# A change to a kernel

A Trainium2 kernel in raw Bass. Each change is traced through the code before it is run; then its result is given, and at the end why.

## The inputs

From the reference program:

~~~python
kernel_name = 'mk_conv_attn_hybrid_d4_conv_nchw256_r4_72a9dc'
~~~

The reference program's inputs, by name, type and shape:

~~~text
x: float32 [4, 64, 16, 16]
L0_conv_Wq: float32 [8, 64]
L0_conv_bq: float32 [8]
L0_conv_Wk: float32 [8, 64]
L0_conv_bk: float32 [8]
L0_conv_Wv: float32 [64, 64]
L0_conv_bv: float32 [64]
L0_conv_gamma: float32 [1]
L1_conv_gn_w: float32 [64]
L1_conv_gn_b: float32 [64]
L1_conv_w_in: float32 [64, 64]
L1_conv_w_dw: float32 [32, 1, 3, 3]
L1_conv_row_wd: float32 [32, 32]
L1_conv_row_bd: float32 [32]
L1_conv_row_wv: float32 [32, 32]
L1_conv_row_bv: float32 [32]
L1_conv_col_wd: float32 [32, 32]
L1_conv_col_bd: float32 [32]
L1_conv_col_wv: float32 [32, 32]
L1_conv_col_bv: float32 [32]
L1_conv_w_out: float32 [64, 32]
L2_attn_W: float32 [64, 64]
L2_ffn_W_gat: float32 [64, 16]
L2_ffn_att_src: float32 [4, 4]
L2_ffn_att_dst: float32 [4, 4]
L2_ffn_b_gat: float32 [16]
L2_ffn_ln_gamma: float32 [16]
L2_ffn_ln_beta: float32 [16]
L2_ffn_W1: float32 [4, 64, 128]
L2_ffn_b1: float32 [4, 128]
L2_ffn_W2: float32 [4, 128, 64]
L2_ffn_b2: float32 [4, 64]
L2_ffn_edge_index: int32 [2, 262144]
L3_attn_w_qkv: float32 [192, 64]
L3_attn_w_proj: float32 [64, 64]
L3_attn_b_proj: float32 [64]
L3_attn_rel_bias: float32 [31]
L3_ffn_gate_w: float32 [64, 16]
L3_ffn_gate_b: float32 [16]
L3_ffn_w1: float32 [16, 64, 128]
L3_ffn_w2: float32 [16, 64, 128]
L3_ffn_w3: float32 [16, 128, 64]
~~~

## The kernel

This version passes the check below. Parts that the changes do not touch are left out, as marked.

~~~python
import math
from contextlib import ExitStack
import concourse.bass as bass
from concourse import mybir
ALU = mybir.AluOpType
ACT = mybir.ActivationFunctionType
AX = mybir.AxisListType
F32 = mybir.dt.float32
F16 = mybir.dt.float16
F32R = mybir.dt.float32r
BF16 = mybir.dt.bfloat16
I32 = mybir.dt.int32
RMAX = bass.bass_isa.ReduceOp.max
P = 128
B, C, HW = 4, 64, 16
NB = HW * HW
M = B * NB
T = M // P
HALF = M // 2
# ... lines 20 to 23 left out
HEADS, NEXP, HID = 4, 4, 128
# ... lines 25 to 30 left out
BLOCK, PER_BLOCK = 64, 8
# ... lines 32 to 35 left out
BINS = 32
# ... lines 37 to 45 left out
BIG = 1e30
WS, AH, AD = 16, 8, 8
KEYS, AG, QUADS = 32, 4, 4
VW = AG * AD + AG
QKV = 7 * C
FE = 16
EPS = 1e-5
# ... lines 53 to 58 stand in the diff
           ("same_quad", P, P), ("sel_hist", P, BINS), ("steps", P, STEPS), ("node", P, T)]
PARTS_B = [("w_attn", C, C), ("triu", C, C), ("w_gat", C, GD),
# ... lines 61 to 67 stand in the diff
def columns(parts):
    at, out = 0, {}
    for name, rows, n in parts:
        out[name] = (rows, at, n)
        at += n
    return out
def build(nc, x, edges, wa, wb, wc, wd, out):
    with ExitStack() as ctx:
        def sb(name, shape, dt=F32):
            return ctx.enter_context(nc.sbuf_tensor(name, shape, dt))
        made = {}
        def S(name):
            if name not in made:
                made[name] = ctx.enter_context(nc.semaphore(name))
            return made[name]
        WA, WB = (sb(n, [P, width(p)]) for n, p in (("WA", PARTS_A), ("WB", PARTS_B)))
# ... lines 84 to 86 left out
        def places(*tensors):
            with ExitStack() as lot:
                return [lot.enter_context(nc.sbuf_tensor(name, [P, n], dt)) for name, n, dt in tensors]
# ... lines 90 to 95 left out
        key = sb("key", [P, EC + CC])
        kept = key[:, EC:]
        place = {}
        for t, p in ((WA, PARTS_A), (WB, PARTS_B), (WC, PARTS_C)):
            for name, (rows, at, n) in columns(p).items():
                place[name] = t[0:rows, at:at + n]
        def W(name):
            return place[name]
        ident = W("ident")
        ps = ctx.enter_context(nc.psum_tensor("ps", [P, 8, 512], F32))
        X0 = sb("X0", [C + 1, M])
        x1 = sb("x1", [C, M])
        tok = sb("tok", [P, T, C])
        nrm = sb("nrm", [P, T, C])
# ... lines 110 to 117 stand in the diff
        small = sb("small", [P, 1024])
        ones = sb("ones", [P, P])
        mean64 = sb("mean64", [C, C])
        halfneg = sb("halfneg", [P, T])
        iota_h = sb("iota_h", [P, M], F16)
        zeros_h = sb("zeros_h", [P, 512], BF16)
        iota_i = CT[:, 0, :].bitcast(I32)
        def of_shared(a, n, dt=F32):
            return shared[:, a:a + n].bitcast(dt) if dt != F32 else shared[:, a:a + n]
        compi, srcc, dig, dlo = (of_shared(k * CC, CC, I32) for k in range(4))
# ... lines 128 to 134 stand in the diff
        def part(a, n, rows=P):
            return big[0:rows, a:a + n]
        def onehot_hist():
            n = BINS * CC // 2
            return [z.bitcast(BF16).rearrange("p (g q) -> p g q", q=4 * BINS) for z in (CTw[:, 0:n], part(SLOTS * M // 2, n))]
        def same_dst(k, s):
            at0 = sum(SLOTS - 1 - j for j in range(k)) * P
            return part(0, SLOTS * M // 2).bitcast(BF16)[:, at0:at0 + (SLOTS - 1 - k) * P], (s - k - 1) * P
        def src_turned():
            return part(0, SLOTS * M // 2).bitcast(BF16).rearrange("p (b n) -> p b n", b=T)
        def src_hot():
            return part(0, SLOTS * M // 2).bitcast(BF16).rearrange("p (s m) -> p s m", s=SLOTS)
        def dst_hot():
            return part(SLOTS * M // 2, SLOTS * M // 2).bitcast(BF16).rearrange("p (s m) -> p s m", s=SLOTS)
# ... lines 149 to 180 left out
        def q3():
            return part(0, HALF)
# ... lines 183 to 186 left out
        def vx():
# ... lines 188 to 194 left out
        def scores_psum(r):
            b, c = 4 + 2 * (r // 2), (r % 2) * 2 * P
            return ps[:, b:b + 2, c:c + 2 * P].rearrange("p a (x k) -> p a x k", k=KEYS)
        def values_psum(u, g):
            return ps[32 * u:32 * u + 32, 0, :].rearrange("p (i a g d) -> p i a g d", i=T, a=2, g=AG)[:, :, :, g, :]
        def own_values(u, g):
            return vx()[32 * g:32 * g + 32, u:T * QUADS:QUADS, :, g * AD:(g + 1) * AD]
        def nrm2():
            return part(8704, T * P).rearrange("p (i c) -> p i c", i=T)
        def fsil(n):
            return part((n % 3) * 512, 512)
        def fhid(n):
            return part(20992 + (n % DEEP) * 512, 512)
        def fhid_r(n, k):
            return FH[:, (2 * (n % DEEP) + k) * 512:(2 * (n % DEEP) + k + 1) * 512]
        def fungated(n):
# ... lines 211 to 216 stand in the diff
            s = (e - BY_PE // 2) % GATE_SLOTS
            return shared[:, M * (s + 1):M * (s + 2)] if s < 3 else L1[:, M * (s - 3):M * (s - 2)]
        def gate_transfer(k):
            if k < 2:
                e, h = BY_PE // 2, slice(k * HALF, (k + 1) * HALF)
            else:
                e, h = BY_PE // 2 + k - 1, slice(0, M)
            return e, h, S("gates_in_odd" if k % 2 else "gates_in_even"), 16 * (k // 2 + 1)
        def v_psum(n):
            return bank(2 * (n % 3))
        def u_psum(n):
            return bank(2 * (n % 3) + 1)
        def lower_rows(h):
            return part(18944 + h * HALF, HALF, C)
        def tokens_r():
            return NR[:, :]
        def tokens_hi():
            return NH[:, :]
# ... lines 235 to 238 left out
        def fw_part(k):
            if k == 2:
                three = fw3_raw().rearrange("p (e n) -> p e n", e=FE)
                return three, FW3[:, :, 0, :], FW3[:, :, 1, :]
            c = slice((k - (k > 2)) * M, (k - (k > 2) + 1) * M)
            return fw12_raw()[:, c], FW12[:, 0, c], FW12[:, 1, c]
        def fdiff():
            return part(23040, P)
        def fexp():
            return part(23168, P)
        def gt(a, n):
            return gtmp[:, a:a + n]
# ... lines 251 to 254 left out
        def cut(a, n, rows=P):
            return small[0:rows, a:a + n]
        nmax, ssum, rsum = cut(0, 8), cut(8, 8), cut(16, 8)
        st6, mv = cut(24, 48), cut(72, 16)
        vareps, rstd = cut(88, 8), cut(96, 8)
# ... lines 260 to 310 left out
            def link(ins):
                count[0] += 1
                ins.then_inc(S(name), 1)
                eng.wait_ge(S(name), count[0])
                return ins
            return link
        def bank(b, n=512, rows=P):
            return ps[0:rows, b, 0:n]
        def bank2(b, rows=P):
            return ps[0:rows, b:b + 2, :].rearrange("p a n -> p (a n)")
# ... lines 321 to 324 left out
        def _(sp):
# ... lines 326 to 335 left out
            sp.dma_start(fw12_raw(), wd[:, 0:2 * FE * HID]).then_inc(S("wd_in"), 16)
            sp.dma_start(fw3_raw(), wd[:, 2 * FE * HID:]).then_inc(S("wd_in"), 16)
# ... lines 338 to 340 left out
            for k in range(FE - BY_PE // 2 + 1):
                e, c, landed, _ = gate_transfer(k)
# ... lines 343 to 346 left out
                sp.dma_start(gate_slot(e)[:, c], gate_rows[e:e + 1, c].to_broadcast([P, c.stop - c.start])).then_inc(landed, 16)
            for h in range(2):
                sp.wait_ge(S("out_ready"), h + 1)
                sp.dma_start(out[2 * h:2 * h + 2].rearrange("b c n -> c b n"),
                             x1[:, h * HALF:(h + 1) * HALF].rearrange("c (b n) -> c b n", b=2)).then_inc(S("written"), 16)
            sp.wait_ge(S("written"), 48)
        @block.gpsimd
        def _(pool):
# ... lines 355 to 365 left out
            def inv_sqrt(n, rows, cols):
                pool.wait_ge(S("vareps"), n)
                nc.gpsimd.tensor_tensor(rstd[0:rows, 0:cols], vareps[0:rows, 0:cols], halfneg[0:rows, 0:cols],
                                        ALU.pow).then_inc(S("rstd"), 1)
# ... lines 370 to 376 left out
            with pool.If(more > 0):
                pool.wait_ge(S("keys_counted"), 1)
                nc.gpsimd.partition_all_reduce(restall, rest, P, RMAX).then_inc(S("left_max"), 1)
                for n in range(HEADS * T):
                    pool.wait_ge(S("general_logits"), n + 1)
                    nc.gpsimd.tensor_tensor(general_row(6), euler.to_broadcast([P, M]), general_row(5),
# ... lines 383 to 385 left out
            pool.wait_ge(S("nrm2"), 1)
            nc.gpsimd.memset(vx(), 0.0).then_inc(S("vx"), 1)
            pool.wait_ge(S("vx"), 1)
# ... lines 389 to 396 stand in the diff
                return nc.gpsimd.tensor_tensor(lo, full, hi.bitcast(F32), ALU.subtract)
            for n in range(2 * FE):
                pool.wait_ge(S("fhid_hi"), n + 1)
                if n >= DEEP:
# ... lines 401 to 404 left out
        def _(pe):
# ... lines 406 to 424 left out
            def keep_warm(mm, n, b=7):
                for _ in range(n):
                    mm(bank(b), zeros_h[:, 0:P], zeros_h[:, 0:512], start=True, stop=True)
# ... lines 428 to 510 left out
            mm(ps[0:C, 4, 0:B], mean64[:, :], mv[0:C, 0:2 * B:2], start=True, stop=True).then_inc(S("gn_mean"), 1)
# ... lines 512 to 603 left out
            with pe.If(more > 0):
# ... lines 605 to 607 left out
                with pe.Fori(0, further) as r:
                    pe.wait_ge(S("more_onehot"), r + 1)
                    for n in range(2 * T):
                        pe.wait_ge(S("more_sb"), r * (2 * T) + (n if n >= 2 else 1))
                        for s in range(SLOTS):
                            last = mm(bank(6 + n % 2), dst_hot()[:, s, (n // 2) * P:(n // 2 + 1) * P],
                                      src_hot()[:, s, (n % 2) * HALF:(n % 2 + 1) * HALF], start=s == 0, stop=s == SLOTS - 1)
                        last.then_inc(S("more_psum"), 1)
                pe.wait_ge(S("more_sb"), further * (2 * T) + 1)
                for n in range(HEADS * (1 + NEXP)):
                    h, k = n // (1 + NEXP), n % (1 + NEXP)
                    if n >= 2:
                        pe.wait_ge(S("general_row"), n - 1)
                    for b in range(T):
                        c = b * 2 * HEADS + h if k == 0 else b * GD + h * NEXP + k - 1
                        column = (asd if k == 0 else h_sb)[:, c:c + 1]
# ... lines 624 to 634 stand in the diff
            for b in range(4):
                mm(bank(4 + b), W("eye_quads")[32 * b:32 * b + 32, :], wbias()[32 * b:32 * b + 32, :].unsqueeze(1).to_broadcast([32, 16, KEYS]),
                   start=True, stop=False, skip_group_check=True)
            pe.wait_ge(S("nrm2"), 1)
            for h in range(2):
                for i in range(4 * h, 4 * h + 4):
                    last = nc.tensor.transpose(ps[:, h, (i % 4) * P:(i % 4 + 1) * P], nrm2()[:, i, :], ident)
                last.then_inc(S("turned_tokens"), 1)
            keep_warm(mm, 5, 2)
# ... lines 644 to 660 left out
            def window_scores(pe, mm, h):
                for i in range(4):
                    for u in range(QUADS):
                        for a in range(2):
                            rows = slice(C * h + 32 * a, C * h + 32 * a + 32)
                            n = i * P + 32 * u
                            last = mm(ps[32 * u:32 * u + 32, 4 + 2 * h + a, i * P:(i + 1) * P], q3()[rows, n:n + KEYS],
                                      k3()[rows, i * QUADS + u].rearrange("p g k -> p (g k)"), start=False, stop=True,
                                      skip_group_check=True)
                last.then_inc(S("s_psum"), 1)
            def window_turn(pe, r):
                pe.wait_ge(S("below_max"), r + 1)
                if r == 3:
                    pe.wait_ge(S("pT"), 1)
                for q in range(4):
                    last = nc.tensor.transpose(ps[:, (1, 2, 3, 1)[r], q * P:(q + 1) * P], near()[:, r, q // 2, q % 2], ident)
# ... lines 677 to 684 stand in the diff
                        c = ((i % 4) * 2 + a) * VW
                        for u in range(QUADS):
# ... lines 687 to 695 stand in the diff
            window_turn(pe, 1)
            window_values(pe, mm, 0)
            window_turn(pe, 2)
            window_turn(pe, 3)
            window_values(pe, mm, 1)
            for h in range(2):
                pe.wait_ge(S("o3_sb"), h + 1)
                for i in range(4 * h, 4 * h + 4):
                    last = nc.tensor.transpose(ps[0:C, 5 + h, (i % 4) * P:(i % 4 + 1) * P], nrm[:, i, :], ident)
                last.then_inc(S("o3T_psum"), 1)
            for h in range(2):
                pe.wait_ge(S("o3T_sb"), h + 1)
                for i in range(4 * h, 4 * h + 4):
# ... lines 709 to 724 stand in the diff
                    pe.wait_ge(S("fw_lo"), (1, 2, 4, 5)[e // 4])
                if n >= 3:
                    pe.wait_ge(S("fhid_u"), n - 2)
                if n >= 3 + BY_PE:
                    pe.wait_ge(S("fgated"), n - 2)
                for k in range(2):
                    for l in range(2):
                        c = (2 * e + k) * HID
                        last = mm((v_psum, u_psum)[k](n), FW12[:, l, c:c + HID], tokens_r()[:, h * HALF:(h + 1) * HALF],
                                  start=l == 0, stop=l == 1)
# ... lines 735 to 744 stand in the diff
            last.then_inc(S("gatesT_psum"), 1)
            pe.wait_ge(S("selr"), 1)
            pe.wait_ge(S("gatesT"), 2)
            for n in range(2 * FE):
                if n == 2:
                    pe.wait_ge(S("gate_lines"), 2)
                if n >= 2:
                    f_hidden(pe, mm, n)
                if n == LAG:
                    pe.wait_ge(S("fw_lo"), 3)
# ... lines 755 to 757 left out
                if n < BY_PE:
                    if n >= 2:
                        pe.wait_ge(S("fgated"), n - 1)
                    mm(bank(6 + n % 2), selr[:, n // 2:n // 2 + 1].to_broadcast([P, P]),
                       GT[:, (n % 2) * HALF:(n % 2 + 1) * HALF], start=True, stop=True).then_inc(S("gate_rows"), 1)
# ... lines 763 to 765 left out
        def _(act):
# ... lines 767 to 775 left out
            def edge_row_out(act, n):
                act.wait_ge(S("edge_rows"), n + 1)
                c = (n % 4) * 4 * P
                nc.scalar.copy(edge_row(n // 4)[:, c:c + 4 * P], bank(6 + n % 2)).then_inc(S("edge_rows_sb"), 1)
# ... lines 780 to 784 left out
            def found_out(act, half):
                act.wait_ge(S("found_psum"), half + 1)
                n = SLOTS // 2 * SPLIT
                nc.scalar.copy(h_found()[:, half * n:(half + 1) * n], ps[:, 3 + half, 0:n]).then_inc(S("found"), 1)
# ... lines 789 to 792 left out
            def expert_gelu(act, e):
                act.wait_ge(S("hid_psum"), e + 1)
                fn(hid(e), bank2(6 * (e % 2)), ACT.Gelu, bias=W("b1")[:, e:e + 1]).then_inc(S("hid"), 1)
            act.wait_ge(S("qk_psum"), 1)
            nc.scalar.copy(qs[:, :], bank2(0, C8)).then_inc(S("q_sb"), 1)
            act.wait_ge(S("v_psum"), 1)
            nc.scalar.copy(vT[:, :, :].rearrange("p i c -> p (i c)"), bank(4)).then_inc(S("v_sb"), 1)
# ... lines 800 to 803 left out
            for b in (1, 3):
                act.wait_ge(S("attnT"), b + 1)
                act.wait_ge(S("attnT_sb"), b)
                nc.scalar.copy(atT[:, b].rearrange("p u n -> p (u n)"), bank(b)).then_inc(S("attnT_sb"), 1)
# ... lines 808 to 826 left out
            nc.scalar.copy(Z, ps[0:PIX, 0:B, 256:256 + C]).then_inc(S("z_sb"), 1)
            act.wait_ge(S("nrmT_psum"), 1)
            nc.scalar.copy(nrmT[0:C, :], bank2(0, C)).then_inc(S("nrmT_sb"), 1)
            ranks_wide(act, 0, SLOTS // 2)
            act.wait_ge(S("nrmT_psum"), 2)
            nc.scalar.copy(nrmT[0:C, :], bank2(0, C)).then_inc(S("nrmT_sb"), 1)
# ... lines 833 to 840 left out
            for e in range(NEXP):
                act.wait_ge(S("expert_psum"), e + 1)
                nc.scalar.copy(expert(e), bank(e)).then_inc(S("expert_sb"), 1)
# ... lines 844 to 846 left out
            nc.scalar.copy(WQr[:, 0:QKV], WC[:, 0:QKV]).then_inc(S("wqkv_hi"), 1)
            for h in range(2):
                c = slice(h * HALF, (h + 1) * HALF)
# ... lines 850 to 890 stand in the diff
                    act.wait_ge(S("f_psum"), n - DEEP + 1)
                nc.scalar.copy(fhid_r(n, 0), fhid(n)).then_inc(S("fhid_hi"), 1)
            def silu(n):
# ... lines 894 to 900 left out
            act.wait_ge(S("gt_zero"), 1)
            nc.scalar.copy(GT[0:3 * FE, 0:HALF], bank(4, rows=3 * FE)).then_inc(S("gatesT"), 1)
            nc.scalar.copy(gate_lines()[:, 0:HALF], ps[4 * FE:5 * FE, 4, :]).then_inc(S("gate_lines"), 1)
# ... lines 904 to 908 left out
            for h in range(2):
                act.wait_ge(S("f_psum"), 2 * FE - 1 + h)
                nc.scalar.copy(lower_rows(h), ps[C:P, 6 + h, :]).then_inc(S("lower_rows"), 1)
        @block.vector
        def _(dve):
# ... lines 914 to 969 left out
            def l0():
# ... lines 971 to 992 left out
                for b in (0, 2):
# ... lines 994 to 996 left out
                    V.tensor_copy(atT[:, b].rearrange("p u n -> p (u n)"), bank(b)).then_inc(S("attnT_sb"), 1)
# ... lines 998 to 1003 left out
                for h in range(2):
                    dve.wait_ge(S("l0_out"), h + 1)
                    V.scalar_tensor_tensor(out=x1[:, h * HALF:(h + 1) * HALF], in0=bank(h, rows=C), scalar=W("gamma"),
                                           in1=X0[0:C, h * HALF:(h + 1) * HALF], op0=ALU.mult,
                                           op1=ALU.add).then_inc(S("x1"), 1)
            def l1():
                dve.wait_ge(S("wa_in"), 16)
                link(V.tensor_scalar(later, iota_h[:, 0:P], W("node")[:, 0:1], None, ALU.is_gt))
                dve.wait_ge(S("x1"), 2)
# ... lines 1013 to 1029 left out
                V.tensor_tensor(gdc, gdc, mv[0:C, 1:2 * B:2], ALU.add).then_inc(S("gn_dev"), 1)
                edges(12)
                dve.wait_ge(S("gn_var"), 1)
                V.tensor_scalar(vareps[0:C, 0:B], ps[0:C, 4, 8:8 + B], EPS, None, ALU.add).then_inc(S("vareps"), 1)
                dve.wait_ge(S("rstd"), 1)
# ... lines 1035 to 1044 left out
                V.tensor_scalar(nbd, W("b_seq"), -1.0, None, ALU.mult).then_inc(S("nbd"), 1)
# ... lines 1046 to 1087 left out
                link(V.tensor_copy(tok[:, :, :].rearrange("p i c -> p (i c)"), bank(4)))
            def layer_norm(n, dup=False):
                for i in range(T):
                    last = V.bn_stats(st6[:, i * 6:i * 6 + 6], tok[:, i, :])
                link(last)
                for i in range(T):
                    last = V.bn_aggr(mv[:, 2 * i:2 * i + 2], st6[:, i * 6:i * 6 + 6])
                link(last)
                V.tensor_scalar(vareps, mv[:, 1:2 * T:2], EPS, None, ALU.add).then_inc(S("vareps"), 1)
                link(V.tensor_tensor(centred[:, :, :], tok[:, :, :], mv[:, 0:2 * T:2].unsqueeze(2).to_broadcast([P, T, C]),
                                     ALU.subtract))
                if n == 5:
                    dve.wait_ge(S("wc_in"), 16)
# ... lines 1101 to 1108 stand in the diff
                    link(V.tensor_tensor(nrm2()[:, :, 0:C], centred[:, :, :], rs, ALU.mult))
                    ins = V.tensor_copy(nrm2()[:, :, C:2 * C], nrm2()[:, :, 0:C])
                else:
                    ins = V.tensor_tensor(nrm[:, :, :], centred[:, :, :], rs, ALU.mult)
                ins.then_inc(S("nrm2" if dup else "nrm"), 1)
            def l2_attention():
                layer_norm(2)
                dve.wait_ge(S("wb_in"), 16)
                link(V.tensor_tensor(Wm, W("w_attn"), W("triu"), ALU.mult))
# ... lines 1118 to 1125 left out
                tv = tok[:, :, :].rearrange("p i c -> p (i c)")
                V.tensor_tensor(tv, bank(4), tv, ALU.add).then_inc(S("t2"), 1)
# ... lines 1128 to 1135 left out
            def edge_blocks(step):
# ... lines 1137 to 1139 left out
                for b in range(NBL):
                    piece = key[:, b * BLOCK:(b + 1) * BLOCK]
                    most = comp[:, b * PER_BLOCK:(b + 1) * PER_BLOCK]
# ... lines 1143 to 1156 left out
            def slot_ranks():
                dve.wait_ge(S("ranks"), 1)
                link(V.tensor_copy(rank, ps[:, 7, 0:SLOTS]))
                V.tensor_tensor(rank_hot.rearrange("p (s k) -> p s k", s=SLOTS), rank.unsqueeze(2).to_broadcast([P, SLOTS, RANKS]),
                                iota_h[:, 0:RANKS].unsqueeze(1).to_broadcast([P, SLOTS, RANKS]), ALU.is_equal).then_inc(S("rank_hot"), 1)
# ... lines 1162 to 1183 left out
            def general_path(more):
                with dve.If(more > 0):
                    V.tensor_copy(key[:, EC:], keptall)
                    V.match_replace(key[:, 0:EC], comp[:, CC - LATE:], key[:, 0:EC], -1.0).then_inc(S("groups_steps"), 1)
# ... lines 1188 to 1192 left out
                    V.tensor_reduce(rest, big[:, 0:EC + CC], AX.X, ALU.add).then_inc(S("keys_counted"), 1)
                    dve.wait_ge(S("left_max"), 2)
                    V.tensor_scalar(groups[:, :], restall[0:1, :], 1.0, float(SLOTS - 1), ALU.max, ALU.add).then_inc(S("groups_steps"), 1)
# ... lines 1196 to 1206 left out
                    with dve.Fori(0, further) as r:
# ... lines 1208 to 1222 left out
                        for n in range(2 * T):
                            dve.wait_ge(S("more_psum"), r * (2 * T) + (n + 1))
                            piece = counts()[:, n // 2, (n % 2) * HALF:(n % 2 + 1) * HALF]
                            V.tensor_tensor(piece, bank(6 + n % 2), piece, ALU.add).then_inc(S("more_sb"), 1)
# ... lines 1227 to 1229 left out
            def general_attention():
# ... lines 1231 to 1234 left out
                for h in range(HEADS):
                    for k in range(1 + NEXP):
                        n = h * (1 + NEXP) + k
                        dve.wait_ge(S("general_row_psum"), n + 1)
                        V.tensor_copy(general_row(k), bank2(2 * (n % 2))).then_inc(S("general_row"), 1)
                    dve.wait_ge(S("general_row"), (h + 1) * (1 + NEXP))
                    for i in range(T):
# ... lines 1242 to 1248 left out
                        V.tensor_scalar(zed, zed, rest2, -80.0, ALU.subtract, ALU.max).then_inc(S("general_logits"), 1)
# ... lines 1250 to 1256 left out
            def graph_projections():
# ... lines 1258 to 1267 left out
                V.tensor_tensor(h_split()[:, :, 2, :], hr, h_split()[:, :, 1, :], ALU.subtract).then_inc(S("h_split"), 1)
# ... lines 1269 to 1273 left out
                V.tensor_reduce(asd, prod.rearrange("p (r k) -> p r k", k=NEXP), AX.X, ALU.add).then_inc(S("asd"), 1)
# ... lines 1275 to 1298 left out
            def graph_attention():
# ... lines 1300 to 1316 left out
                for m, (i0, i1) in enumerate(LOTS):
# ... lines 1318 to 1333 left out
                    most = top[:, i0 * HEADS:i1 * HEADS].rearrange("p (i h) -> p i h", i=lot)
                    link(V.tensor_reduce(most, every.rearrange("p i k h -> p i h k"), AX.X, ALU.max))
                    V.tensor_tensor(every, every, most.unsqueeze(2).to_broadcast([P, lot, ENTRIES, HEADS]),
                                    ALU.subtract).then_inc(S("below_top"), 1)
# ... lines 1338 to 1364 left out
                V.tensor_scalar(vareps, mv3[:, 1:2 * T:2], EPS, None, ALU.add).then_inc(S("vareps"), 1)
                link(V.tensor_tensor(g3, g3, mv3[:, 0:2 * T:2].unsqueeze(2).to_broadcast([P, T, GD]), ALU.subtract))
                dve.wait_ge(S("rstd"), 4)
# ... lines 1368 to 1372 left out
                m1, m2, oh1, oh2 = gt(192, 8), gt(200, 8), gt(208, 32), gt(240, 32)
                top2(sc, NEXP, m1, m2, oh1, oh2, gt(272, 32), gt(304, 8))
                V.tensor_tensor(gat_d(), m2, m1, ALU.subtract).then_inc(S("topd2"), 1)
                dve.wait_ge(S("gexp"), 1)
                g1, g2 = gt(328, 8), gt(336, 8)
# ... lines 1378 to 1380 left out
                gates = gt(344, 32)
# ... lines 1382 to 1389 left out
                tv = tok[:, :, :].rearrange("p i c -> p (i c)")
                V.tensor_tensor(tv, tv, prod[:, 0:HALF], ALU.add).then_inc(S("t3"), 1)
                dve.wait_ge(S("t3"), 1)
            def top2(vals, n, m1, m2, oh1, oh2, tmp, w):
                def by(z):
                    return z.rearrange("p (i k) -> p i k", i=T)
                def each(z):
                    return z.unsqueeze(2).to_broadcast([P, T, n])
                order = W("order")[:, 0:n].unsqueeze(1).to_broadcast([P, T, n])
                for m, oh in ((m1, oh1), (m2, oh2)):
                    link(V.tensor_reduce(m, by(vals), AX.X, ALU.max))
                    link(V.tensor_tensor(by(oh), by(vals), each(m), ALU.is_equal))
                    link(V.tensor_tensor(by(oh), by(oh), order, ALU.mult))
                    link(V.tensor_reduce(w, by(oh), AX.X, ALU.max))
                    link(V.tensor_tensor(by(oh), by(oh), each(w), ALU.is_equal))
                    if m is m1:
                        link(V.scalar_tensor_tensor(out=tmp, in0=oh, scalar=-BIG, in1=vals, op0=ALU.mult, op1=ALU.add))
                        vals = tmp
            def mix(gates, n, g1, g2, oh1, oh2):
                def by(z):
                    return z.rearrange("p (i k) -> p i k", i=T)
# ... lines 1411 to 1420 stand in the diff
                dve.wait_ge(S("wqkv_hi"), 1)
                V.tensor_tensor(WQr[:, QKV:2 * QKV], WC[:, 0:QKV], WQr[:, 0:QKV].bitcast(F32), ALU.subtract).then_inc(S("wqkv_lo"), 1)
                for h in range(2):
                    c = slice(h * HALF, (h + 1) * HALF)
                    dve.wait_ge(S("turned_tokens"), h + 1)
                    if h == 0:
                        V.tensor_copy(tokens_r()[0:C, c], bank(h, rows=C))
# ... lines 1428 to 1445 stand in the diff
                    link(V.tensor_reduce(negmax, scores_psum(r), AX.X, ALU.max, negate=True))
                    V.tensor_tensor(near()[:, r].rearrange("p a i (g k) -> p a (i g) k", k=KEYS), scores_psum(r),
                                    negmax.unsqueeze(3).to_broadcast([P, 2, 8, KEYS]), ALU.add).then_inc(S("below_max"), 1)
                for r in range(T // 2):
                    below_max(r)
                for h in range(2):
                    dve.wait_ge(S("weighted_psum"), h + 1)
                    o = ps[:, 4 * h, 0:8 * VW].rearrange("p (n c) -> p n c", n=8)
                    rd = gt(64 + 32 * h, 32).rearrange("p (n g) -> p n g", n=8)
                    link(V.reciprocal(rd, o[:, :, AG * AD:]))
# ... lines 1456 to 1498 stand in the diff
                        dve.wait_ge(S("gate_rows"), n + 1)
                    else:
                        dve.wait_ge(S("fsil"), n + 1)
# ... lines 1502 to 1504 left out
                    V.tensor_tensor(fhid(n), bank(6 + n % 2) if n < BY_PE else v_psum(n), fungated(n), ALU.mult).then_inc(S("fgated"), 1)
# ... lines 1506 to 1523 left out
                dve.wait_ge(S("gt_zero"), 1)
                V.tensor_copy(GT[0:3 * FE, HALF:M], bank(5, rows=3 * FE)).then_inc(S("gatesT"), 1)
                V.tensor_copy(gate_lines()[:, HALF:M], ps[4 * FE:5 * FE, 5, :]).then_inc(S("gate_lines"), 1)
# ... lines 1527 to 1547 left out
    for name, (rows, at, n) in columns(parts).items():
        out[0:rows, at:at + n] = pieces[name].reshape(rows, n)
    return out
def layouts(v):
    import numpy as np
    f = np.float32
    def rows(w, b):
        return np.concatenate([w.T, b[None, :]], 0)
    def down(a, n):
        return np.concatenate([a] * n, 0)
# ... lines 1558 to 1573 left out
    window_bias = np.where(same, v["L3_attn_rel_bias"][key[None, :] % WS - pos[:, None] % WS + WS - 1], f(0.0))
    window_mask = np.where(same, f(0.0), f(-BIG))
# ... lines 1576 to 1591 left out
    a = {
# ... lines 1593 to 1596 left out
        "w_seq": np.concatenate([diagonal(v["L1_conv_" + n]) for n in ("row_wd", "row_wv", "col_wd", "col_wv")], 1),
        "b_seq": down(np.stack([v["L1_conv_" + n] for n in ("row_bd", "row_bv", "col_bd", "col_bv")], 1), B),
        "w_out": down(v["L1_conv_w_out"].T, B), "upsample": upsample,
        "same_quad": np.tile(np.eye(4, dtype=f), (BINS, BINS)), "sel_hist": np.repeat(tiled_bins, 4, 0),
        "steps": down(0.5 - np.arange(BINS - STEPS, BINS, dtype=f)[None, :], P),
        "node": np.arange(M, dtype=f).reshape(T, P).T,
    }
    b = {
        "w_attn": v["L2_attn_W"], "triu": np.triu(np.ones((C, C), f), 1), "w_gat": v["L2_ffn_W_gat"],
        "att_row": down(np.concatenate([v["L2_ffn_att_src"].reshape(1, GD), v["L2_ffn_att_dst"].reshape(1, GD)], 1), P),
        "b_gat": down(v["L2_ffn_b_gat"][None, :], P), "ln_gamma": down(v["L2_ffn_ln_gamma"][None, :], P),
        "ln_beta": down(v["L2_ffn_ln_beta"][None, :], P), "order": down(FE - np.arange(FE, dtype=f)[None, :], P),
        "w1": v["L2_ffn_W1"].transpose(1, 0, 2), "b1": v["L2_ffn_b1"].T, "w2": v["L2_ffn_W2"].transpose(1, 0, 2),
        "b2": v["L2_ffn_b2"],
    }
# ... lines 1612 to 1618 stand in the diff
    d = {
        "fw12": down(np.stack([v["L3_ffn_w1"].transpose(1, 0, 2), v["L3_ffn_w2"].transpose(1, 0, 2)], 2).reshape(C, -1), 2),
        "fw3": v["L3_ffn_w3"].transpose(1, 0, 2),
    }
    return packed(PARTS_A, a), packed(PARTS_B, b), packed(PARTS_C, c), packed(PARTS_D, d)
def kernel(**inputs):
    import numpy as np
    import concourse.bacc as bacc
    from concourse.bass_utils import run_bass_kernel_spmd
    v = {name: np.asarray(a) for name, a in inputs.items()}
# ... lines 1629 to 1636 left out
~~~

## The check

Each version is built for the chip and then run in the instruction-level simulator with its race detector on. The run must end, and the outputs must be finite and agree with the reference within bounds. A version can fail by a data race, a semaphore race, a deadlock, NaN or inf, wrong values, a read of memory that it has not written, or a refusal by the build. The simulator fills memory that was never written with NaN and refuses most reads of bytes that still belong to an earlier tile. The race detector takes semaphore waits and drains, with what follows from them, as order. Queue order serves between TensorE's matmuls and transposes, except in the row-tile case below; on another engine it does not order a compute instruction's write after an earlier compute instruction's read, whatever the distance. It also counts as data races, when nothing orders them, two engines on one PSUM bank and 32-partition quadrant, reads included; two matmuls from different row tiles of one tiling mode into one bank and quadrant; and two Pool instructions in which different Q7 cores both read or both write the same 16 partitions, the cores being counted from each operand's start partition. A wait on an engine's compute instruction covers its earlier compute instructions. Most reads of SBUF or PSUM bytes last written under another tensor's name are refused, padding included.

## Change 1, to the kernel above

~~~diff
--- before.py
+++ after.py
@@ -53,6 +53,7 @@
 BY_PE = 4
 LAG, DEEP = 5, 6
 GATE_SLOTS = 5
+FAR = 3e38
 PARTS_A = [("ident", P, P), ("wqk", C + 1, 32 + C8), ("wv", C + 1, C), ("gamma", C, 1),
            ("gn_w", C, 1), ("gn_b", C, 1), ("w_in", C, 2 * INNER), ("w_dw", P, 9),
            ("w_seq", P, 4 * P), ("b_seq", P, 4), ("w_out", P, C), ("upsample", PIX, NB),
@@ -61,7 +62,7 @@
            ("att_row", P, 2 * GD), ("b_gat", P, GD), ("ln_gamma", P, GD), ("ln_beta", P, GD),
            ("order", P, FE), ("w1", C, NEXP * HID), ("b1", HID, NEXP), ("w2", HID, NEXP * C), ("b2", 1, NEXP * C)]
 PARTS_C = [("wq_pad", P, 3 * C), ("wk_pad", P, 3 * C), ("wv3", P, C), ("w_proj", C + 1, C),
-           ("window_bias", P, KEYS), ("window_mask", P, KEYS), ("gate", C + 1, FE), ("sel_gate", P, FE), ("own_row", P, AG), ("eye_quads", P, P)]
+           ("window_bias", P, KEYS), ("window_mask", P, KEYS), ("gate", C, FE), ("gate_bias", P, FE), ("sel_gate", P, FE), ("own_row", P, AG), ("eye_quads", P, P)]
 PARTS_D = [("fw12", P, 2 * FE * HID), ("fw3", HID, FE * C)]
 def width(parts):
     return sum(n for _, _, n in parts)
@@ -110,8 +111,8 @@
         centred = sb("centred", [P, T, C])
         nrmT = sb("nrmT", [C + 1, M])
         vT = nrm
-        _, FH, NR, NH, _, WQr, _, GT = places(("pad_f", 1536, F32), ("FHr", 6144, F32R), ("N4r", M, F32R), ("N4h", M, F32R),
-                               ("pad_g", 1024, F32), ("WQr", 2 * QKV, F32R), ("pad_h", 4096 - 2 * QKV, F32), ("GTr", M, F32R))
+        _, FH, NR, NH, _, WQr, _, GT, _, GH = places(("pad_f", 1536, F32), ("FHr", 6144, F32R), ("N4r", M, F32R), ("N4h", M, F32R),
+                               ("pad_g", 1024, F32), ("WQr", 2 * QKV, F32R), ("pad_h", 4096 - 2 * QKV, F32), ("GTr", M, F32R), ("pad_i", 2560, F32), ("GHr", T * 5 * FE, F32R))
         big = sb("big", [P, 96 * 256], F32)
         at = CT[:, 3:5, :].rearrange("p a n -> p (a n)").rearrange("p (i m) -> p i m", i=T)
         atT = CT[:, 5:7, :].rearrange("p a n -> p (a n)").rearrange("p (b u n) -> p b u n", b=B, u=2)
@@ -128,7 +129,6 @@
         far, hi16, lo16 = (of_shared(4 * CC + k * CC // 2, CC // 2, BF16) for k in range(3))
         comp, keptall = of_shared(6 * CC, CC), of_shared(7 * CC, CC)
         gtmp = sb("gtmp", [P, 640])
-        gates_hi = sb("gates_hi", [P, T * FE], F32R)
         selr = sb("selr", [P, FE], F32R)
         gate_rows = nc.dram_tensor("gate_rows", (FE, M), F32, kind="Internal").ap()
         block = ctx.enter_context(nc.Block())
@@ -211,6 +211,8 @@
             return part(16896 + (n % 3) * 512, 512)
         def gates80():
             return part(18432, T * 5 * FE).rearrange("p (i k) -> p i k", i=T)
+        def gates80_r():
+            return GH[:, :].rearrange("p (i k) -> p i k", i=T)
         def gate_lines():
             return big[4 * FE:5 * FE, 12288:12288 + M]
         def gate_slot(e):
@@ -389,8 +391,19 @@
             for g in range(AG):
                 last = nc.gpsimd.memset(vx()[32 * g:32 * g + 32, :, :, AG * AD + g], 1.0)
             last.then_inc(S("vx"), 1)
+            pool.wait_ge(S("vx"), 2)
+            def weights_lo(k):
+                raw, hi, lo = fw_part(k)
+                pool.wait_ge(S("fw_hi"), k + 1)
+                if k > 0:
+                    pool.wait_ge(S("fw_lo"), k)
+                nc.gpsimd.tensor_tensor(lo, raw, hi.bitcast(F32), ALU.subtract).then_inc(S("fw_lo"), 1)
+            for k in range(5):
+                weights_lo(k)
+            pool.wait_ge(S("fw_lo"), 5)
             pool.wait_ge(S("weighted_psum"), 2)
             nc.gpsimd.memset(GT[:, :].bitcast(F32), 0.0).then_inc(S("gt_zero"), 1)
+            pool.wait_ge(S("gt_zero"), 1)
             nc.gpsimd.memset(gates80(), 0.0).then_inc(S("gt_zero"), 1)
             inv_sqrt(6, P, T)
             def rest_of(lo, full, hi):
@@ -624,11 +637,6 @@
                         last = mm(ps[:, 2 * (n % 2) + b // 4, (b % 4) * P:(b % 4 + 1) * P], column.to_broadcast([P, P]), ident,
                                   start=True, stop=True)
                     last.then_inc(S("general_row_psum"), 1)
-            def transpose_twice(n, norm):
-                pe.wait_ge(S("nrm2"), norm)
-                for i in range(T):
-                    last = nc.tensor.transpose(ps[:, i // 4, (i % 4) * P:(i % 4 + 1) * P], nrm2()[:, i, :], ident)
-                last.then_inc(S("twice_psum"), 1)
             pe.wait_ge(S("t3"), 1)
             keep_warm(mm, 10)
             pe.wait_ge(S("wbias"), 1)
@@ -677,8 +685,7 @@
                 last.then_inc(S("sT_psum"), 1)
             def window_values(pe, mm, h):
                 if h == 0:
-                    pe.wait_ge(S("v3_sb"), 1)
-                    pe.wait_ge(S("v3_half"), 1)
+                    pe.wait_ge(S("v3_sb"), 2)
                 pe.wait_ge(S("pT"), 2 * h + 2)
                 for i in range(4 * h, 4 * h + 4):
                     for a in range(2):
@@ -687,9 +694,7 @@
                             last = mm(ps[32 * u:32 * u + 32, 4 * h, c:c + VW], pT()[:, i // 2, a, i % 2, 32 * u:32 * u + 32],
                                       vx()[:, QUADS * i + u, a, :], start=True, stop=True)
                 last.then_inc(S("weighted_psum"), 1)
-            pe.wait_ge(S("q3_sb"), 1)
-            pe.wait_ge(S("k3_sb"), 1)
-            pe.wait_ge(S("k3_half"), 1)
+            pe.wait_ge(S("qk3_sb"), 2)
             window_scores(pe, mm, 0)
             window_scores(pe, mm, 1)
             window_turn(pe, 0)
@@ -709,16 +714,28 @@
                     last = mm(ps[:, h, (i % 4) * C:(i % 4 + 1) * C], nrmT[:, i * P:(i + 1) * P], W("w_proj"),
                               start=True, stop=True)
                 last.then_inc(S("l3_out"), 1)
-            keep_warm(mm, 14)
-            transpose_twice(1, 2)
             keep_warm(mm, 4)
-            pe.wait_ge(S("nrmT4_sb"), 1)
-            for i in range(T):
-                last = mm(ps[:, 4, i * FE:(i + 1) * FE], nrmT[:, i * P:(i + 1) * P], W("gate"), start=True, stop=True)
-            last.then_inc(S("logit_psum"), 1)
+            pe.wait_ge(S("t4_half"), 2)
             for i in range(T):
                 last = nc.tensor.transpose(ps[0:C, 6 + i // 4, (i % 4) * P:(i % 4 + 1) * P], tok[:, i, :], ident)
             last.then_inc(S("tokT_psum"), 1)
+            keep_warm(mm, 8, 5)
+            pe.wait_ge(S("centred"), 1)
+            for h in range(2):
+                for i in range(4 * h, 4 * h + 4):
+                    last = nc.tensor.transpose(ps[0:C, 2 + h, (i % 4) * P:(i % 4 + 1) * P], centred[:, i, :], ident)
+                last.then_inc(S("centredT_psum"), 1)
+            keep_warm(mm, 3, 5)
+            for h in range(2):
+                pe.wait_ge(S("centredT_half" if h else "centredT_sb"), 1)
+                for i in range(4 * h, 4 * h + 4):
+                    last = mm(ps[:, 4, i * FE:(i + 1) * FE], nrmT[0:C, i * P:(i + 1) * P], W("gate"), start=True, stop=True)
+            last.then_inc(S("logit_psum"), 1)
+            pe.wait_ge(S("nrm2"), 2)
+            for i in range(T):
+                last = nc.tensor.transpose(ps[:, 3 * (i // 4), (i % 4) * P:(i % 4 + 1) * P], nrm2()[:, i, :], ident)
+            last.then_inc(S("twice_psum"), 1)
+            keep_warm(mm, 8, 5)
             def f_hidden(pe, mm, n):
                 e, h = n // 2, n % 2
                 if h == 0 and e % 4 == 0:
@@ -735,10 +752,11 @@
                     last.then_inc(S("fhid_psum"), 1)
             pe.wait_ge(S("tokens_r"), 2)
             f_hidden(pe, mm, 0)
+            pe.wait_ge(S("tokens_r"), 3)
             pe.wait_ge(S("ldiff"), 1)
             f_hidden(pe, mm, 1)
             pe.wait_ge(S("tokT"), 1)
-            keep_warm(mm, 18)
+            keep_warm(mm, 3, 5)
             pe.wait_ge(S("gates80"), 1)
             for i in range(T):
                 last = nc.tensor.transpose(ps[0:5 * FE, 4 + i // 4, (i % 4) * P:(i % 4 + 1) * P], gates80()[:, i, :], ident)
@@ -850,41 +868,46 @@
                 act.wait_ge(S("turned_tokens"), h + 1)
                 nc.scalar.copy(tokens_hi()[C:P, c], ps[C:P, h, :]).then_inc(S("half_hi"), 1)
             nc.scalar.copy(tokens_r()[0:C, HALF:M], bank(1, rows=C)).then_inc(S("half_hi"), 1)
+            def weights_hi(k):
+                raw, hi, _ = fw_part(k)
+                nc.scalar.copy(hi, raw).then_inc(S("fw_hi"), 1)
+            act.wait_ge(S("wd_in"), 32)
+            weights_hi(0)
             act.wait_ge(S("qk3_psum"), 1)
-            nc.scalar.mul(q3(), bank(2), float(AD) ** -0.5).then_inc(S("q3_sb"), 1)
+            nc.scalar.mul(q3(), bank(2), float(AD) ** -0.5)
             act.wait_ge(S("keys_natural"), 1)
             for g in range(AG // 2):
                 last = fn(k3()[:, :, g, :], keys_natural().rearrange("p (n k) -> p n k", k=KEYS), ACT.Copy, scale=W("own_row")[:, g:g + 1])
-            last.then_inc(S("k3_sb"), 1)
+            last.then_inc(S("qk3_sb"), 1)
+            weights_hi(1)
             act.wait_ge(S("v3_psum"), 1)
             act.wait_ge(S("vx"), 2)
             for k in range(3 * AG):
                 last = nc.scalar.copy(own_values(k // AG, k % AG), values_psum(k // AG, k % AG))
             last.then_inc(S("v3_sb"), 1)
-            def weights_hi(k):
-                raw, hi, _ = fw_part(k)
-                nc.scalar.copy(hi, raw).then_inc(S("fw_hi"), 1)
             def turned_exp(act, r):
                 act.wait_ge(S("sT_psum"), r + 1)
                 fn(pT()[:, r].rearrange("p a i q -> p (a i q)"), bank((1, 2, 3, 1)[r]), ACT.Exp).then_inc(S("pT"), 1)
-            for r in range(T // 2):
-                turned_exp(act, r)
-            act.wait_ge(S("wd_in"), 32)
-            weights_hi(0)
+            weights_hi(2)
+            turned_exp(act, 0)
+            turned_exp(act, 1)
+            weights_hi(3)
+            turned_exp(act, 2)
+            turned_exp(act, 3)
+            weights_hi(4)
             for h in range(2):
                 act.wait_ge(S("o3T_psum"), h + 1)
                 nc.scalar.copy(nrmT[0:C, h * HALF:(h + 1) * HALF], bank(5 + h, rows=C)).then_inc(S("o3T_sb"), 1)
-            for k in range(1, 5):
-                weights_hi(k)
             nc.scalar.copy(selr[:, :], W("sel_gate")).then_inc(S("selr"), 1)
+            act.wait_ge(S("tokT_psum"), 1)
+            nc.scalar.copy(x1[:, :], bank2(6, C)).then_inc(S("tokT"), 1)
+            act.wait_ge(S("centredT_psum"), 1)
+            nc.scalar.copy(nrmT[0:C, 0:HALF], bank(2, rows=C)).then_inc(S("centredT_sb"), 1)
             act.wait_ge(S("twice_psum"), 1)
-            nc.scalar.copy(nrmT[0:C, :], bank2(0, C)).then_inc(S("nrmT4_sb"), 1)
-            nc.scalar.copy(tokens_hi(), bank2(0)).then_inc(S("tokens_hi"), 1)
-            nc.scalar.copy(tokens_r()[0:C, :], bank2(0, C)).then_inc(S("tokens_r"), 1)
+            nc.scalar.copy(tokens_hi().rearrange("p (a n) -> p a n", a=2), ps[:, 0:4:3, :]).then_inc(S("tokens_hi"), 1)
+            nc.scalar.copy(tokens_r()[0:C, :].rearrange("p (a n) -> p a n", a=2), ps[0:C, 0:4:3, :]).then_inc(S("tokens_r"), 1)
             act.wait_ge(S("ldiff"), 1)
             fn(fexp(), fdiff(), ACT.Exp).then_inc(S("fexp"), 1)
-            act.wait_ge(S("tokT_psum"), 1)
-            nc.scalar.copy(x1[:, :], bank2(6, C)).then_inc(S("tokT"), 1)
             def hidden_hi(n):
                 act.wait_ge(S("fgated"), n + 1)
                 if n >= DEEP:
@@ -1101,8 +1124,6 @@
                     V.tensor_tensor(wbias(), W("window_bias"), W("window_mask"), ALU.add).then_inc(S("wbias"), 1)
                 if n <= 3:
                     edges(4 if n == 2 else 3)
-                if n == 6:
-                    weights_lo(1)
                 dve.wait_ge(S("rstd"), n)
                 rs = rstd.unsqueeze(2).to_broadcast([P, T, C])
                 if dup:
@@ -1411,10 +1432,11 @@
                 V.tensor_tensor(by(gates), by(oh1), g1.unsqueeze(2).to_broadcast([P, T, n]), ALU.mult)
                 link(V.tensor_tensor(by(oh2), by(oh2), g2.unsqueeze(2).to_broadcast([P, T, n]), ALU.mult))
                 link(V.tensor_tensor(gates, gates, oh2, ALU.add))
-            def tokens_lo(n):
+            def tokens_lo(n, h, b):
                 dve.wait_ge(S("tokens_hi"), n)
                 dve.wait_ge(S("tokens_r"), 2 * n - 1)
-                V.tensor_tensor(tokens_r()[C:P, :], ps[C:P, 0:2, :].rearrange("p a n -> p (a n)"), tokens_hi()[C:P, :].bitcast(F32),
+                c = slice(h * HALF, (h + 1) * HALF)
+                V.tensor_tensor(tokens_r()[C:P, c], ps[C:P, b, :], tokens_hi()[C:P, c].bitcast(F32),
                                 ALU.subtract).then_inc(S("tokens_r"), 1)
             def window_attention():
                 layer_norm(5, dup=True)
@@ -1428,18 +1450,19 @@
                     dve.wait_ge(S("half_hi"), h + 1)
                     V.tensor_tensor(tokens_r()[C:P, c], ps[C:P, h, :], tokens_hi()[C:P, c].bitcast(F32),
                                     ALU.subtract).then_inc(S("half_tokens"), 1)
+                link(V.memset(gt(256, 64), -FAR))
                 dve.wait_ge(S("qk3_psum"), 1)
                 V.tensor_copy(keys_natural(), bank(3)).then_inc(S("keys_natural"), 1)
                 dve.wait_ge(S("keys_natural"), 1)
                 for g in range(AG // 2, AG):
                     last = V.tensor_scalar(k3()[:, :, g, :], keys_natural().rearrange("p (n k) -> p n k", k=KEYS),
                                            W("own_row")[:, g:g + 1], None, ALU.mult)
-                last.then_inc(S("k3_half"), 1)
+                last.then_inc(S("qk3_sb"), 1)
                 dve.wait_ge(S("v3_psum"), 1)
                 dve.wait_ge(S("vx"), 2)
                 for k in range(3 * AG, 4 * AG):
                     last = V.tensor_copy(own_values(k // AG, k % AG), values_psum(k // AG, k % AG))
-                last.then_inc(S("v3_half"), 1)
+                last.then_inc(S("v3_sb"), 1)
                 def below_max(r):
                     dve.wait_ge(S("s_psum"), r // 2 + 1)
                     negmax = gt(16 * r, 16).rearrange("p (a x) -> p a x", a=2)
@@ -1456,43 +1479,56 @@
                     V.tensor_tensor(nrm[:, 4 * h:4 * h + 4, :].rearrange("p i (a g d) -> p (i a) g d", a=2, g=AG),
                                     o[:, :, 0:AG * AD].rearrange("p n (g d) -> p n g d", g=AG),
                                     rd.unsqueeze(3).to_broadcast([P, 8, AG, AD]), ALU.mult).then_inc(S("o3_sb"), 1)
-                weights_lo(0)
                 for h in range(2):
                     dve.wait_ge(S("l3_out"), h + 1)
                     tv = tok[:, 4 * h:4 * h + 4, :].rearrange("p i c -> p (i c)")
-                    link(V.tensor_tensor(tv, bank(h, 4 * C), tv, ALU.add))
-            def weights_lo(k):
-                raw, hi, lo = fw_part(k)
-                dve.wait_ge(S("fw_hi"), k + 1)
-                V.tensor_tensor(lo, raw, hi.bitcast(F32), ALU.subtract).then_inc(S("fw_lo"), 1)
+                    V.tensor_tensor(tv, bank(h, 4 * C), tv, ALU.add).then_inc(S("t4_half"), 1)
+                dve.wait_ge(S("t4_half"), 2)
             def last_ffn():
-                layer_norm(6, dup=True)
-                lg, m1, m2, oh1, oh2 = gt(64, 128), gt(192, 8), gt(200, 8), gt(208, 128), gt(336, 128)
-                def by(z):
+                for i in range(T):
+                    last = V.bn_stats(st6[:, i * 6:i * 6 + 6], tok[:, i, :])
+                link(last)
+                for i in range(T):
+                    last = V.bn_aggr(mv[:, 2 * i:2 * i + 2], st6[:, i * 6:i * 6 + 6])
+                link(last)
+                V.tensor_scalar(vareps, mv[:, 1:2 * T:2], EPS, None, ALU.add).then_inc(S("vareps"), 1)
+                V.tensor_tensor(centred[:, :, :], tok[:, :, :], mv[:, 0:2 * T:2].unsqueeze(2).to_broadcast([P, T, C]),
+                                ALU.subtract).then_inc(S("centred"), 1)
+                dve.wait_ge(S("centred"), 1)
+                dve.wait_ge(S("centredT_psum"), 2)
+                V.tensor_copy(nrmT[0:C, HALF:M], bank(3, rows=C)).then_inc(S("centredT_half"), 1)
+                dve.wait_ge(S("rstd"), 6)
+                link(V.tensor_tensor(nrm2()[:, :, 0:C], centred[:, :, :], rstd.unsqueeze(2).to_broadcast([P, T, C]), ALU.mult))
+                V.tensor_copy(nrm2()[:, :, C:2 * C], nrm2()[:, :, 0:C]).then_inc(S("nrm2"), 1)
+                def by(z, n=FE):
                     return z.rearrange("p (i k) -> p i k", i=T)
-                weights_lo(2)
-                weights_lo(3)
-                weights_lo(4)
+                def each(z):
+                    return z.unsqueeze(2).to_broadcast([P, T, FE])
+                lg, most, two, marked = gt(64, 128), gt(192, 64), gt(256, 64), gt(320, 128)
+                gates, total = gt(448, 128), gt(576, 8)
                 dve.wait_ge(S("logit_psum"), 1)
-                link(V.tensor_reduce(m1, by(ps[:, 4, 0:T * FE]), AX.X, ALU.max))
-                V.tensor_tensor(by(fdiff()), by(ps[:, 4, 0:T * FE]), m1.unsqueeze(2).to_broadcast([P, T, FE]),
-                                ALU.subtract).then_inc(S("ldiff"), 1)
-                tokens_lo(1)
+                link(V.tensor_tensor(by(lg), by(ps[:, 4, 0:T * FE]), each(rstd), ALU.mult))
+                link(V.tensor_tensor(by(lg), by(lg), W("gate_bias").unsqueeze(1).to_broadcast([P, T, FE]), ALU.add))
+                for i in range(T):
+                    last = V.max(most[:, 8 * i:8 * i + 8], lg[:, FE * i:FE * (i + 1)])
+                link(last)
+                V.tensor_tensor(by(fdiff()), by(lg), each(most[:, 0::8]), ALU.subtract).then_inc(S("ldiff"), 1)
+                link(V.tensor_copy(by(two)[:, :, 0:2], by(most)[:, :, 0:2]))
+                for i in range(T):
+                    last = V.match_replace(marked[:, FE * i:FE * (i + 1)], two[:, 8 * i:8 * i + 8], lg[:, FE * i:FE * (i + 1)], FAR)
+                link(last)
+                tokens_lo(1, 0, 0)
                 dve.wait_ge(S("fexp"), 1)
-                top2(fexp(), FE, m1, m2, oh1, oh2, lg, gt(464, 8))
-                g0, g1, g2 = gt(472, 8), gt(480, 8), gt(488, 8)
-                link(V.tensor_tensor(g0, m1, m2, ALU.add))
-                link(V.reciprocal(g0, g0))
-                V.tensor_tensor(g1, m1, g0, ALU.mult)
-                link(V.tensor_tensor(g2, m2, g0, ALU.mult))
-                gates = gt(496, 128)
-                mix(gates, FE, g1, g2, oh1, oh2)
+                link(V.scalar_tensor_tensor(out=gates, in0=marked, scalar=FAR, in1=fexp(), op0=ALU.is_equal, op1=ALU.mult))
+                link(V.tensor_reduce(total, by(gates), AX.X, ALU.add))
+                link(V.reciprocal(total, total))
+                link(V.tensor_tensor(by(gates), by(gates), each(total), ALU.mult))
                 dve.wait_ge(S("gt_zero"), 2)
                 V.tensor_copy(gates80()[:, :, 4 * FE:5 * FE], by(gates))
-                link(V.tensor_copy(gates_hi[:, :], gates))
-                V.tensor_copy(gates80()[:, :, 0:FE], by(gates_hi[:, :].bitcast(F32)))
-                V.tensor_tensor(gates80()[:, :, 2 * FE:3 * FE], by(gates), by(gates_hi[:, :].bitcast(F32)),
+                link(V.tensor_copy(gates80_r()[:, :, 0:FE], by(gates)))
+                V.tensor_tensor(gates80_r()[:, :, 2 * FE:3 * FE], by(gates), gates80()[:, :, 0:FE],
                                 ALU.subtract).then_inc(S("gates80"), 1)
+                tokens_lo(1, 1, 3)
                 def gated(n):
                     dve.wait_ge(S("fhid_u"), n + 1)
                     if n < BY_PE:
@@ -1612,7 +1648,7 @@
     c = {
         "wq_pad": down(np.pad(qkv[0:C].T, ((0, 0), (C, C))), 2), "wk_pad": down(np.pad(qkv[C:2 * C].T, ((0, 0), (C, C))), 2), "wv3": down(qkv[2 * C:3 * C].T, 2),
         "w_proj": rows(v["L3_attn_w_proj"], v["L3_attn_b_proj"]), "window_bias": window_bias, "window_mask": window_mask,
-        "gate": np.concatenate([v["L3_ffn_gate_w"], v["L3_ffn_gate_b"][None, :]], 0),
+        "gate": v["L3_ffn_gate_w"], "gate_bias": down(v["L3_ffn_gate_b"][None, :], P),
         "sel_gate": np.concatenate([np.eye(FE, dtype=f), np.zeros((FE, FE), f), np.eye(FE, dtype=f), np.zeros((P - 3 * FE, FE), f)], 0),
         "own_row": np.tile(np.repeat(np.eye(AG, dtype=f), AD, 0), (4, 1)), "eye_quads": np.tile(np.eye(KEYS, dtype=f), (QUADS, QUADS)),
     }
~~~

### Trace

1. The diff in order.
   - `FAR` is added. `gate` shrinks to C rows and `gate_bias` [P,16] is added to PARTS_C.
   - `places` gains `pad_i` (2560) and `GHr` (640, F32R). `gates_hi` is dropped, and `gates80_r()` views GH.
   - Pool takes over all five `weights_lo`, using `fw_hi` and `fw_lo`, and gains a wait on `gt_zero`.
   - PE: `transpose_twice` is removed. Waits become `v3_sb` 2, `qk3_sb` 2, `t4_half` 2, `centred`, `centredT_*`, `nrm2` 2 and `tokens_r` 3. Centred tokens go to banks 2/3, logits to bank 4, the doubled tokens to banks 0/3, and warming to bank 5.
   - Act: `weights_hi` is interleaved, `tokT` moves earlier, and the `nrmT` half, `tokens_hi` and `tokens_r` are written from banks 0 and 3.
   - Vector: `tokens_lo(n,h,b)`, a gtmp filler, `t4_half`, the rewritten `last_ffn`, and `gates80_r` writes.
   - Host: the gate bias becomes broadcast rows.

2. Do the merged semaphores race? `qk3_sb` gets one increment after Act's two key writes and one after Vector's two. PE waits for 2, so both are required. Act's q3 write lost its own increment, but it is an earlier Act instruction than the one that increments, and the check's rule covers it. `v3_sb` likewise needs both increments. `t4_half` goes 1, 2 and is awaited at 2 by PE and Vector. No wait can be met by the wrong subset.

3. Can the Pool loop stall? k=0 waits `fw_hi` 1, k=2 waits `fw_hi` 3 and `fw_lo` 2, and k=4 waits `fw_hi` 5 and `fw_lo` 4. Act gives `weights_hi(0)` before q3, (1) after the keys, (2) after the values, (3) after two exps and (4) after four. Act's values need `vx` 2, which Pool gives before the loop. Its exps need PE turns and Vector's `below_max`, neither of which waits on `fw_lo`. PE needs `fw_lo` only in the expert phase. Pool then takes `weighted_psum` 2 and `inv_sqrt(6)`. No cycle. Whether the earlier FW writes meet old users of that memory depends on left-out placement lines.

4. PSUM, new banks. Centred transposes enter banks 2 and 3 after the turned scores were read, since `pT` reached 4 for the second value group. PE's copy into bank 3 for the doubled tokens follows its wait on `centredT_half`, given by Vector's read of that bank. Bank 0 was released by `t4_half` 2. The slice `0:4:3` selects banks 0 and 3, matching `3 * (i // 4)` for i=0 (0), i=3 (0), i=4 (3) and i=7 (3).

5. Expert banks: f_hidden(0) writes banks 0 and 1 after `tokens_r` 2, which is Act's read plus Vector's bank-0 read. f_hidden(1) writes 2 and 3 after `tokens_r` 3, Vector's bank-3 read. Vector reaches that last `tokens_lo(1,1,3)` without waiting on f_hidden(1). Bank 4 is rewritten by the gate transposes after `ldiff`, past the logit read. These close.

6. `nrmT`: the halves are rewritten from centred tokens only after `centredT_psum`, which PE raises after its projection matmuls. The logits read rows 0:64 and wait on both halves. The new normalisation is (centred @ W) * rstd + bias, equal to the former product. `gate_bias` is supplied under WC.

7. Selection: gtmp pieces are 64..192, 192..256, 256..320, 320..448, 448..576 and 576..584, all disjoint and below 640. The filler has -3e38 in 256..320. Two maxima per token replace its first two entries, so `match_replace` marks two logits with 3e38. The six fillers meet no ordinary logit. `is_equal` times exp, summed and normalised, gives the two-way softmax. The values are sound.

8. Where does GH lie? M=1024, QKV=448. The `places` offsets in words are: pad_f 0, FH 1536, NR 7680, NH 8704, pad_g 9728, WQr 10752, pad_h 11648, GT 14848, pad_i 15872, GH 15872+2560=18432 to 19072. The lot is released and `big` is allocated next, and `gates80()` is `part(18432, 640)`. So GH and gates80 name the same bytes, as the equal offsets intend.

9. Who last writes what is read? Pool's `memset(gates80(), 0.0)` writes all 80 columns as `big`. Vector then writes columns 64:80 as `big`. Next `link(V.tensor_copy(gates80_r()[:, :, 0:FE], by(gates)))` writes columns 0:16 as `GHr`. The following instruction takes `gates80()[:, :, 0:FE]` as its second input: those bytes are named `big` and were last written as `GHr`. For i=0 that is words 18432..18447, for i=4 18752..18767, for i=7 18992..19007. Every one is affected.

10. Could an intervening write restore the name? The link only orders completion. The `big` memset is earlier, forced by `gt_zero` 2, and the `big` copy touches columns 64:80 only. PE's transposes then read `gates80()[:, i, :]`, columns 0:80 as `big`, including 0:16 and 32:48 last written as `GHr`. The other printed round-trips stay in one name: `tokens_hi()[...].bitcast(F32)`, `hi.bitcast(F32)`, `WQr[:, 0:QKV].bitcast(F32)`, `GT[:, :].bitcast(F32)`, and the removed `gates_hi[:, :].bitcast(F32)`. This one does not, and the check refuses such a read.

11. Ranking: ordering, banks and arithmetic close where printed. The possible hazard from earlier weight splitting rests on unseen placement. The cross-name read in the gate split occurs on every schedule and is first met at Vector's subtraction, before PE's gate transposes. The forecast is a refusal of that read of bytes belonging to another tensor.

Verdict before the run: it reads memory that it has not written, or goes out of bounds (chance of passing: 13 in 100).

### Result

The version read memory that it had not written, or went out of bounds.

~~~text
RuntimeError: Attempt to read data for sbuf tensor big (id: 29) accessed memory that's potentially conflicting with
  - GHr (line 90, 
~~~

## Trying a fix

Step 9 found this fault: the refused read belongs to `big` (id 29), and the conflicting writer is `GHr`, allocated at line 90, where the printed message is cut. Step 10 adds PE's transposes. Giving both readers, the zeroing and the copy one tensor name mends it.

~~~diff
--- before.py
+++ after.py
@@ -211,5 +211,5 @@
             return part(16896 + (n % 3) * 512, 512)
         def gates80():
-            return part(18432, T * 5 * FE).rearrange("p (i k) -> p i k", i=T)
+            return GH[:, :].bitcast(F32).rearrange("p (i k) -> p i k", i=T)
         def gates80_r():
             return GH[:, :].rearrange("p (i k) -> p i k", i=T)
~~~

Pool's zeroing, Vector's writes and both later reads now all name `GHr` at the same words, and the F32 view keeps the values. `GT` is already zeroed through such a view. No space or semaphore changes. The remaining risk is a second fault hidden behind the refusal, chiefly the earlier weight splitting over left-out placements, or a later read of these words as `big`. The printed `lower_rows` are written before use, so passing is likely. Chance of passing: 80 in 100.

The patched version passed the check.

The run confirms that one name for the gate words meets the check; the patched version was not run on a chip. Addresses, order and values are as before, so the patch quiets the check while the program does the same, and gives up no overlap or part of the change. The forecast's "written before use" for `lower_rows` rests on a reader in left-out lines. No further place to mend shows in the printed code.

## Why change 1 failed

The deciding rule is the check's own: most reads of bytes last written under another tensor's name are refused, as Vector's subtraction was. Before the change the rounded gates stood in a separate tensor, `gates_hi`, and were read back under that name, while the gate block was written and read as `big` throughout.

The repair changes names only. By the code, the copy is linked before the read and the bytes are the intended ones, so only the checker objects.

The trace in hindsight. Step 9 decided it, with step 8's offset sum behind it, and both hold. Step 1 is wrong in two details that do not bear on the fault: Act copies its `nrmT` half from bank 2, not from banks 0 and 3, and the `keep_warm(mm, 4)` that remains before the token transposes still warms bank 7. Step 3 left the placement of the FW memory open because those lines are left out, and step 11 carried that doubt. The patched version keeps the same Pool splitting and clears it for the simulator. It also clears the bank 0/3 routing and the filler-based selection there, and says nothing about the chip.

To carry over. When two tensors deliberately share bytes, list for each read the name of the last write to those columns. Do this above all where a change adds a view in another dtype that replaces a separate tensor.
